# A change to a kernel

A Trainium2 kernel in raw Bass. Each change is traced through the code before it is run; then its result is given, and at the end why.

## The inputs

From the reference program:

~~~python
kernel_name = 'mk_seq_postln_d1_jaxref_r8_8279a6'
~~~

The reference program's inputs, by name, type and shape:

~~~text
L0_attn_hidden_states: float32 [8, 512, 256]
L0_attn_Wq: float32 [256, 256]
L0_attn_Wk: float32 [256, 256]
L0_attn_Wv: float32 [256, 256]
L0_attn_Wo: float32 [256, 256]
L0_attn_Wg1: float32 [8, 256]
L0_attn_Wg2: float32 [256, 8]
L0_attn_o_norm_weight: float32 [8]
L0_ffn_shared_w1: float32 [2, 256, 176]
L0_ffn_shared_b1: float32 [2, 176]
L0_ffn_shared_w2: float32 [2, 176, 256]
L0_ffn_shared_b2: float32 [2, 256]
L0_ffn_routed_w1: float32 [16, 256, 176]
L0_ffn_routed_b1: float32 [16, 176]
L0_ffn_routed_w2: float32 [16, 176, 256]
L0_ffn_routed_b2: float32 [16, 256]
L0_ffn_centroids: float32 [16, 256]
L0_ffn_bias: float32 [16]
~~~

## The kernel

This version passes the check below. Parts that the changes do not touch are left out, as marked.

~~~python
from contextlib import ExitStack
import concourse.bass as bass
from concourse import mybir
from concourse.alu_op_type import AluOpType as ALU
ACT = mybir.ActivationFunctionType
AX = mybir.AxisListType
F32 = mybir.dt.float32
F16 = mybir.dt.float16
BF16 = mybir.dt.bfloat16
I32 = mybir.dt.int32
P = 128
B, S, D = 8, 512, 256
H, HD = 32, 8
CHUNK, TOPK = 32, 4
NCH = S // CHUNK
NT = S // P
KT = D // P
CPT = P // CHUNK
KORDER = (0, 1, 3, 2)
HG = 4
NG = H // HG
SLOTS = 4
HW = 64
CR = SLOTS * HD
QW = D + D + D + HD
NE, NS, DF, KR = 16, 2, 176, 4
FS, FR = NS * DF, NE * DF
NSH = 3
CHUNKS = [(0, P), (P, P), (2 * P, FS - 2 * P)] + [(FS + P * i, P) for i in range(FR // P)]
NC = len(CHUNKS)
SCALE = HD ** -0.5
BIG = 1e30
PAD = -3e38
CHOSEN = 3e38
TOPW = NCH + 5
UNIT = 2.0 ** 15
OFF = 2.0 ** 15
ROOT = 0x5F3759DF
MOFF = {3: 0, 2: 512, 0: 896, 1: 1024}
POFF = {0: 0, 1: 512, 3: 896, 2: 1024}
SW = 1280
NU = 5
TU = NG * NU
RING = 2
PAIRS = ((0, 1, 0, 1, 0), (2, 1, 0, 2, 1), (0, 1, 2, 0, 1), (2, 0, 1, 2, 1))
BACK = ((2, 2, 2, 2, 2), (3, 3, 3, 3, 3), (3, 2, 4, 3, 3), (3, 3, 3, 3, 2))
C_FIRST, C_TOPK, C_MAX, C_BIAS = (0, 3), (3, 11), (11, 23), (23, 25)
MAX_STEPS = 2
MU = TU // MAX_STEPS
MC = (C_MAX[1] - C_MAX[0]) // MAX_STEPS
DEALT = [(c, part) for c in range(MC) for part in range(8)]
def dealt(u):
    return DEALT[u * len(DEALT) // MU:(u + 1) * len(DEALT) // MU]
C_ID, C_COS, C_SIN, C_AVG, C_BM, C_GM, C_SM, C_ONW, C_RB, C_B1 = 0, 128, 144, 160, 164, 180, 244, 308, 309, 325
C_W = C_B1 + NC
H_ID, H_IND, H_W = 0, 128, 192
G_ID, G_CQ, G_W = 0, 128, 384
ROW_G1 = 64
GP = 2 * NE + NS
def build(nc, xT_d, x_d, wa_d, wg2_d, wo_d, w1_d, w2_d, cent_d, b2_d, cf_d, ch_d, cg_d, one_d, out_d):
    with ExitStack() as ctx:
        def sb(name, shape, dt=F32):
            return ctx.enter_context(nc.sbuf_tensor(name, shape, dt))
        def sem(name):
            return ctx.enter_context(nc.semaphore(name))
        W1 = sb("W1", [P, 2, KT, FS + FR], F16)
        W2 = sb("W2", [P, 2, NC, D], F16)
        WA = sb("WA", [P, KT, QW])
        WO = sb("WO", [P, KT, D])
        CENT = sb("CENT", [P, 2, KT, NE], F16)
        ROWS = sb("ROWS", [P, FR], F16)
        WG2 = ROWS[ROW_G1:ROW_G1 + HD, 0:2 * D].bitcast(F32)
        onehot = ROWS[0:GP, :]
        CF = sb("CF", [P, C_W])
        CH = sb("CH", [P, H_W], F16)
        CG = sb("CG", [P, G_W], BF16)
        xT = sb("xT", [P, KT, S])
        UK = sb("UK", [P, 6144])
        UQ = sb("UQ", [P, HG * SW])
        EK = UK[:, 0:4096].bitcast(F16).rearrange("p (t h w) -> p t h w", t=NT, h=H)
        rot = UK[:, 4096:6144].rearrange("p (t c) -> p t c", t=NT)
        EQ = UQ[:, 0:4096].bitcast(F16).rearrange("p (t h w) -> p t h w", t=NT, h=H)
        PT = (UK[:, 0:HG * SW].rearrange("p (h w) -> p h w", h=HG),
              UQ[:, :].rearrange("p (h w) -> p h w", h=HG))
        ropeb = sb("ropeb", [P, 2 * D])
        KB = ropeb[:, :].rearrange("p (k d) -> p k d", k=KT)
        osb = ropeb
        v = sb("v", [P, NT, D])
        x = v
        qT = sb("qT", [P, KT, S])
        eg = qT[:, :, :].rearrange("p k s -> p (k s)").rearrange("p (t d) -> p t d", t=NT)
        gmask = sb("gmask", [P, H, TOPW])
        rep = sb("rep", [P, H, TOPW])
        cbias = sb("cbias", [P, NT, H, NCH], F16)
        qET = sb("qET", [P, H // 2, S], F16)
        qf = qET[:, :, :].rearrange("p a s -> p (a s)").bitcast(F32)
        aT = qf[:, 0:1024].rearrange("p (k s) -> p k s", k=KT)
        kz = sb("kz", [P, H // 2, S], F16)
        CM = sb("CM", [P, H, SW // CHUNK])
        cmf = CM[:, :, :].rearrange("p h c -> p (h c)")
        top8 = cmf[:, 0:H * 8].rearrange("p (h e) -> p h e", h=H)
        otok = cmf[:, 0:NT * 2 * HG * (HD + 1)].rearrange("p (t h d) -> p t h d", t=NT, h=2 * HG)
        sq = cmf[:, 512:512 + NT * 2 * HG * HD].rearrange("p (t h d) -> p t h d", t=NT, h=2 * HG)
        vst = sb("vst", [P, 2, NT, HG, HD + 1])
        repf = rep[:, :, :].rearrange("p h w -> p (h w)")
        ms, ry, rt = (repf[:, n * NT * H:(n + 1) * NT * H] for n in range(3))
        st6 = repf[:, 3 * NT * H:3 * NT * H + NT * 6].rearrange("p (t s) -> p t s", t=NT)
        mv = repf[:, 3 * NT * H + NT * 6:3 * NT * H + NT * 8].rearrange("p (t s) -> p t s", t=NT)
        x1n = sb("x1n", [P, NT, D])
        x1T = sb("x1T", [P, 2, KT, S], F16)
        er = sb("er", [P, NT, NE])
        CENTF = er[:, 0:KT, :]
        sc = sb("sc", [P, NT, TOPW])
        rtop = sb("rtop", [P, NT, 8])
        rrep = sb("rrep", [P, NT, TOPW])
        gat = er
        negm = rtop[:, :, :].rearrange("p t e -> p (t e)")
        gsum = sb("gsum", [P, NT])
        gsp = sb("gsp", [P, NT, GP], F16)
        GR = sb("GR", [P, S])
        g1T = GR[ROW_G1:ROW_G1 + HD, :]
        gTp = GR[0:GP, 0:S // 2].bitcast(F16)
        B2 = GR[0:GP, S // 2:S].bitcast(F16).rearrange("p (e d) -> p e d", e=2)
        hr = sb("hr", [P, 2, S])
        B2F = hr[0:GP, 0, 0:D]
        hp = sb("hp", [P, 2, 2, S], F16)
        PS = ctx.enter_context(nc.psum_tensor("PS", [P, 8, 512], F32))
        PSH = PS[:, :, :].bitcast(F16)
        BK_H, BK_G, BK_Y = 4, 5, 6
        BK_PV, BK_OT = 4, 5
        ident = CF[:, C_ID:C_ID + P]
        cos = CF[:, C_COS:C_COS + 16].rearrange("p (t f) -> p t f", t=NT)
        sin = CF[:, C_SIN:C_SIN + 16].rearrange("p (t f) -> p t f", t=NT)
        avg = CF[:, C_AVG:C_AVG + CPT]
        bmask = CF[:, C_BM:C_BM + 16]
        gm_c = CF[:, C_GM:C_GM + 64].rearrange("p (t n) -> p t n", t=NT)
        sm_c = CF[:, C_SM:C_SM + 64].rearrange("p (t n) -> p t n", t=NT)
        onw = CF[:, C_ONW:C_ONW + 1]
        rbias = CF[:, C_RB:C_RB + NE]
        b1 = CF[:, C_B1:C_B1 + NC]
        identh = CH[:, H_ID:H_ID + P]
        ind = CH[:, H_IND:H_IND + 64].rearrange("p (t n) -> p t n", t=NT)
        identb = CG[:, G_ID:G_ID + P]
        causal_q = CG[:, G_CQ:G_CQ + 2 * P]
        s_const = sem("s_const")
        s_small = sem("s_small")
        s_w = [sem(f"s_w{n}") for n in range(4)]
        s_init = sem("s_init")
        s_one = sem("s_one")
        act_w = sem("act_w")
        dve_w = sem("dve_w")
        s_xT = sem("s_xT")
        s_x = sem("s_x")
        s_out = sem("s_out")
        pe_proj = sem("pe_proj")
# ... lines 156 to 162 left out
        dve_kb = sem("dve_kb")
        pe_gate = sem("pe_gate")
        dve_gm = sem("dve_gm")
        pe_ek = sem("pe_ek")
        act_kz = sem("act_kz")
# ... lines 168 to 177 left out
        act_eg = sem("act_eg")
# ... lines 179 to 186 left out
        dve_on = sem("dve_on")
# ... lines 188 to 207 left out
        dve_out = sem("dve_out")
        def settled_wait(eng, which, count):
            if not isinstance(count, int):
                count = eng.to_reg(count)
                eng.wait_ge(s_one, 1)
            eng.wait_ge(which, count)
        block = ctx.enter_context(nc.Block())
        N_CONST, N_SMALL = 4, 5
        @block.sync
        def _(sp):
# ... lines 218 to 233 left out
            def load_xT(b):
                sp.dma_start(xT[:, :, :], xT_d[bass.ds(b, 1)].rearrange("o (k p) s -> p (o k) s", p=P)).then_inc(s_xT, 16)
            def load_x(b):
                settled_wait(sp, pool_v, (b + 1) * NG + 1)
                sp.dma_start(x[:, :, :], x_d[bass.ds(b, 1)].rearrange("o (t p) d -> p (o t) d", p=P)).then_inc(s_x, 16)
            def store(b):
                settled_wait(sp, dve_out, (b + 1) * NT)
                sp.dma_start(out_d[bass.ds(b, 1)].rearrange("o (t p) d -> p (o t) d", p=P), x1n[:, :, :]).then_inc(s_out, 16)
            sp.wait_ge(pe_g1, 1)
            load_xT(1)
            load_x(0)
            for b in range(1, B - 1):
                settled_wait(sp, pe_g1, b + 1)
                load_xT(b + 1)
                store(b - 1)
# ... lines 249 to 254 left out
        def _(pe):
# ... lines 256 to 260 left out
            def project_v(b, j):
                if j == 0:
                    pe.wait_ge(s_xT, 16 * b + 16)
                for k in range(KT):
                    pe.matmul(PS[:, BK_Y + j // 2, (j % 2) * D:(j % 2 + 1) * D], xT[:, k, j * P:(j + 1) * P],
                              WA[:, k, 2 * D:3 * D], start=(k == 0), stop=(k == KT - 1))
            def project_qk(b, j):
                for k in range(KT):
                    mm = pe.matmul(PS[:, j, :], xT[:, k, j * P:(j + 1) * P], WA[:, k, 0:2 * D],
                                   start=(k == 0), stop=(k == KT - 1))
                mm.then_inc(pe_proj, 1)
            def project(b, first, last):
                for j in range(first, last):
                    project_v(b, j)
                    project_qk(b, j)
            def rank_rows(b):
                pe.wait_ge(act_v, 2 * b + 2)
                for k in range(KT):
                    mm = pe.matmul(PS[ROW_G1:ROW_G1 + HD, BK_Y, :], WA[:, k, 3 * D:QW], xT[:, k, :], start=(k == 0),
                                   stop=(k == KT - 1), tile_position=(0, ROW_G1))
                mm.then_inc(pe_g1, 1)
            def transpose_q(b, first, last):
                for m in range(KT):
                    for j in range(first, last):
                        mm = pe.transpose(PS[:, m, j * P:(j + 1) * P], rot[:, j, m * P:(m + 1) * P], ident)
                    if last == NT:
                        mm.then_inc(pe_qT, 1)
            def chunk_means(b, first, last):
                for j in range(first, last):
                    for m in range(KT):
                        mm = pe.matmul(PS[:, BK_Y + 1, D + m * NCH + j * CPT:D + m * NCH + (j + 1) * CPT],
                                       rot[:, j, D + m * P:D + (m + 1) * P], avg, start=True, stop=True)
                if last == NT:
                    mm.then_inc(pe_km, 1)
            def chunk_gates(b):
                pe.wait_ge(act_qT, (b + 1) * KT)
                pe.wait_ge(dve_kb, (b + 1) * KT)
                for j, bank in ((1, 3), (2, 0), (3, 1)):
                    for m in range(KT):
                        mm = pe.matmul(PS[:, bank, m * D:(m + 1) * D], qT[:, m, j * P:(j + 1) * P], KB[:, m, :],
                                       start=True, stop=True)
                    mm.then_inc(pe_gate, 1)
            def stack(E, bank, g, done):
                for j in range(NT):
                    for pr in range(2):
                        mm = pe.transpose(PSH[:, bank, pr * S + j * P:pr * S + (j + 1) * P],
                                          E[:, j, bass.ds(g * HG + 2 * pr, 2), :].rearrange("p h w -> p (h w)"), identh)
                mm.then_inc(done, 1)
# ... lines 309 to 349 left out
            def x1_transpose(m):
                pe.wait_ge(dve_ln, (m + 1) * NT)
                for k in range(KT):
                    for j in range(NT):
                        mm = pe.transpose(PS[:, 4 + k, j * P:(j + 1) * P], x1n[:, j, k * P:(k + 1) * P], ident)
                    mm.then_inc(pe_x1T, 1)
            def router(m):
                pe.wait_ge(dve_z, 2 * m + 1)
                pe.wait_ge(act_x1T, (m + 1) * KT)
                pe.wait_ge(dve_x1T, (m + 1) * KT)
                pe.wait_ge(act_g1, min(m + 2, B) if isinstance(m, int) else m + 2)
                for j in range(NT):
                    for n, (k, a, c) in enumerate((k, a, c) for k in range(KT) for a, c in ((0, 0), (0, 1), (1, 0))):
                        mm = pe.matmul(PS[:, BK_Y, j * NE:(j + 1) * NE], x1T[:, a, k, j * P:(j + 1) * P], CENT[:, c, k, :],
                                       start=(n == 0), stop=(n == 3 * KT - 1))
                mm.then_inc(pe_rt, 1)
            def gate_rows(m):
                settled_wait(pe, dve_g, m + 1)
                for j in range(NT):
                    mm = pe.transpose(PSH[0:GP, BK_Y + 1, j * P:(j + 1) * P], gsp[:, j, :], identh)
                mm.then_inc(pe_gT, 1)
            def open_outputs(m):
                pe.wait_ge(act_gT, m + 1)
                for j in range(NT):
                    for e in range(2):
                        pe.matmul(PS[:, BK_Y + j // 2, (j % 2) * D:(j % 2 + 1) * D], gTp[:, j * P:(j + 1) * P], B2[:, e, :],
                                  start=(j % 2 == 0 and e == 0), stop=False, skip_group_check=True)
            def hidden_cols(c):
                return CHUNKS[c] if isinstance(c, int) else (FS + (c - NSH) * P, P)
            def up(m, c, part):
                f0, w = hidden_cols(c)
                if part == 0:
# ... lines 382 to 388 left out
            def gate_of(m, c):
                pe.wait_ge(dve_h, m * (NC - NSH) + c - NSH + 1)
                pe.matmul(PS[:, BK_G, :], onehot[:, bass.ds((c - NSH) * P, P)], gTp, start=True, stop=True).then_inc(pe_h, 1)
            def down(m, c, slot, j):
                w = hidden_cols(c)[1]
# ... lines 394 to 402 left out
            def turn(b, m, more):
# ... lines 404 to 432 left out
                pe.wait_ge(act_g1, b + 1)
                settled_wait(pe, dve_gm, b * 3 + 1)
                for i in range(NG // 2):
                    for u in range(2):
# ... lines 437 to 451 left out
                if m is None:
                    pe.wait_ge(s_init, 2)
                settled_wait(pe, dve_gm, (b + 1) * 3)
                for i in range(MAX_STEPS):
                    for u in range(MU):
# ... lines 457 to 478 left out
                def restack(j):
                    settled_wait(pe, dve_bias, b * NT + j + 1)
                    if j >= 2:
                        pe.wait_ge(act_eq2, b * 2 * NT + 2 * (j - 1))
                    elif j == 1:
                        pe.wait_ge(act_eg, 2 * b + 2)
                    for n in range(2):
                        for pr in range(8):
                            mm = pe.transpose(PSH[:, (2, 0)[j % 2] + n, pr * P:(pr + 1) * P],
                                              EQ[:, j, 16 * n + 2 * pr:16 * n + 2 * pr + 2, :].rearrange("p h w -> p (h w)"), identh)
                        mm.then_inc(pe_eq2, 1)
                def late_down(c):
                    for j in range(NT):
                        down(m, c, c % 2, j)
# ... lines 493 to 504 left out
                if m is not None:
                    late_down(NC - 2)
                    late_down(NC - 1)
                settled_wait(pe, act_eq2, (b + 1) * 2 * NT)
                def unit(g, gs, d):
                    pe.wait_ge(act_p, b * TU + g * NU + d + 1 + RING - BACK[gs][d])
                    if gs == 1 and d == 0 and m is not None:
                        pe.wait_ge(dve_z, 2 * m + 3)
                    key_unit(g, PAIRS[gs][d], d)
# ... lines 514 to 525 left out
                def to_tokens(g):
                    n = b * NG + g
                    pe.wait_ge(dve_o, n + 1 + 1)
                    pe.wait_ge(dve_otok, n + 1)
                    for j in range(NT):
                        mm = pe.transpose(PS[:, BK_OT, j * P:(j + 1) * P], osb[:, j * P:(j + 1) * P], ident)
                    mm.then_inc(pe_oT, 1)
                def group(g, gs):
                    for d in range(3):
                        unit(g, gs, d)
                    if gs > 1:
                        to_tokens(g - 2)
                    for t in range(NT):
                        outputs(g - 1, gs - 1, t)
                        if t + 3 < NU:
                            unit(g, gs, t + 3)
# ... lines 542 to 557 left out
                if more:
                    project(b + 1, 1, NT - 1)
                pe.wait_ge(dve_on, (b + 1) * (NG // 2))
                for k in range(KT):
                    for j in range(NT):
# ... lines 563 to 595 left out
        def _(act):
            for credit in (act_kz, act_eq, act_h):
                act.sem_inc(credit, 1)
            act.wait_ge(s_const, 16 * N_CONST)
            nc.scalar.activation(hr[:, 1, 0:1], CF[:, 0:1], ACT.Exp).then_inc(act_p, RING)
            for n in range(2):
                act.wait_ge(s_w[n], 16)
                nc.scalar.activation(W1[:, 0, n, :], (UK, UQ)[n][:, 0:FS + FR], ACT.Copy).then_inc(act_w, 1)
            def high_w2(n):
                c0, c1 = ((0, 13), (13, NC))[n]
                act.wait_ge(s_w[n + 2], 16)
                src = qf if n == 0 else kz[:, :, :].rearrange("p a s -> p (a s)").bitcast(F32)
                nc.scalar.activation(W2[:, 0, c0:c1, :].rearrange("p c n -> p (c n)"), src[:, 0:(c1 - c0) * D],
                                     ACT.Copy).then_inc(act_w, 1)
            def relu(m, c, slot):
                w = CHUNKS[c][1] if isinstance(c, int) else P
                act.wait_ge(pe_h, m * NC + c + 1)
                act.wait_ge(pool_hp, m * NC + c + 1)
                bias = b1[0:w, c:c + 1] if isinstance(c, int) else b1[:, bass.ds(c, 1)]
                nc.scalar.activation(hr[0:w, slot, :], PS[0:w, BK_H, :], ACT.Relu, bias=bias).then_inc(act_h, 1)
            def high(m, c, slot):
                w = CHUNKS[c][1] if isinstance(c, int) else P
                if isinstance(c, int) and c < NSH:
                    act.wait_ge(act_h, m * NC + c + 2)
                else:
                    act.wait_ge(dve_h, m * (NC - NSH) + c - NSH + 2)
                act.wait_ge(pe_y, m * NC + c + 1)
                nc.scalar.activation(hp[0:w, slot, 0, :], hr[0:w, slot, :], ACT.Copy).then_inc(s_high, 1)
            def chunks(m, first, last):
                for c in range(first, last):
                    relu(m, c, c % 2)
                    high(m, c, c % 2)
            def x1T_parts(m):
                for k in range(KT):
                    act.wait_ge(pe_x1T, m * KT + k + 1)
                    if k == 0:
                        act.wait_ge(pe_y, m * NC + 2)
                    nc.scalar.activation(x1T[:, 0, k, :], PS[:, 4 + k, :], ACT.Copy).then_inc(act_x1T, 1)
            def route(m):
                act.wait_ge(pe_rt, m + 1)
                nc.scalar.activation(er[:, :, :].rearrange("p t e -> p (t e)"), PS[:, BK_Y, 0:NT * NE], ACT.Exp,
                                     scale=-1.0).then_inc(act_rt, 1)
            def gate_rows(m):
                act.wait_ge(pe_gT, m + 1)
                nc.scalar.activation(gTp, PSH[0:GP, BK_Y + 1, 0:S], ACT.Copy).then_inc(act_gT, 1)
            def stack_high(b, first, last):
                for j in range(first, last):
                    act.wait_ge(dve_rope, b * NT + j + 1)
                    if j == 0:
                        act.wait_ge(pe_pv, b * NG + 2)
                    for E, c0, s0, step in ((EQ, 0, 0, 1), (EK, D, 0, 2)):
                        src = rot[:, j, c0:c0 + D].rearrange("p (h d) -> p h d", h=H).unsqueeze(2).to_broadcast([P, H, 2, HD])
                        dst = E[:, j, :, 0:CR].rearrange("p h (s d) -> p h s d", s=SLOTS)[:, :, s0:s0 + step + 1:step, :]
                        nc.scalar.activation(dst, src, ACT.Copy).then_inc(act_e, 1)
            def copy_v(b):
                for i in range(2):
                    act.wait_ge(pe_proj, b * NT + 2 * i + 2)
                    if i == 0:
                        act.wait_ge(dve_x1, 2 * b + 1)
                    nc.scalar.activation(v[:, 2 * i:2 * i + 2, :].rearrange("p t d -> p (t d)"), PS[:, BK_Y + i, :],
                                         ACT.Copy).then_inc(act_v, 1)
            def turn(b, m, more):
# ... lines 658 to 673 left out
                for i in range(0, NG // 2):
                    for u in range(2):
                        n = b * NG + i * 2 + u
                        if m is not None:
                            c = i * 2 + C_TOPK[0] + u
                            relu(m, c, (C_TOPK[0] + u) % 2)
                        act.wait_ge(pe_ek, n + 1)
                        nc.scalar.activation(kz[:, bass.ds(i * 4 + u * 2, 2), :],
                                             PSH[:, 2, :].rearrange("p (a s) -> p a s", a=2), ACT.Copy).then_inc(act_kz, 1)
                        act.wait_ge(pe_eq, n + 1)
                        nc.scalar.activation(qET[:, bass.ds(i * 4 + u * 2, 2), :],
                                             PSH[:, 3, :].rearrange("p (a s) -> p a s", a=2), ACT.Copy).then_inc(act_eq, 1)
                if m is not None:
                    for i in range(0, MAX_STEPS):
                        for u in range(MC):
                            c = i * MC + C_MAX[0] + u
                            relu(m, c, (C_MAX[0] + u) % 2)
                            high(m, c, (C_MAX[0] + u) % 2)
                for i in range(2):
                    act.wait_ge(pe_g, 2 * b + i + 1)
                    nc.scalar.activation(eg[:, 2 * i:2 * i + 2, :].rearrange("p t d -> p (t d)"), PS[:, i, :], ACT.Exp,
                                         scale=-1.0).then_inc(act_eg, 1)
                act.wait_ge(pe_mx, (b + 1) * TU + 1)
                for j in range(NT):
                    if m is not None and j == 0:
                        relu(m, NC - 2, NC % 2)
                    if m is not None and j == 3:
                        high(m, NC - 1, (NC - 1) % 2)
                    for n in range(2):
                        act.wait_ge(pe_eq2, (b * NT + j) * 2 + n + 1)
                        nc.scalar.activation(qET[:, 8 * n:8 * n + 8, j * P:(j + 1) * P],
                                             PSH[:, (2, 0)[j % 2] + n, :].rearrange("p (a s) -> p a s", a=8),
                                             ACT.Copy).then_inc(act_eq2, 1)
                    if m is not None and j == 1:
                        relu(m, NC - 1, (NC - 1) % 2)
                        high(m, NC - 2, NC % 2)
                def probabilities(g, gs):
                    for d in range(NU):
                        act.wait_ge(pe_sc, b * TU + g * NU + d + 1)
                        if d == 0:
                            act.wait_ge(pe_pv, b * NG + g + 1)
                        bank = (0, 2, BK_Y)[PAIRS[gs][d]]
                        src = PS[:, bank:bank + 2, :]
                        if d < HG:
                            o = 512 * (d // 2)
                            dst = PT[gs % 2][:, 2 * (d % 2):2 * (d % 2) + 2, o:o + 512]
                        else:
                            dst = PT[gs % 2].rearrange("p (a e) w -> p e a w", e=2)[:, :, :, 1024:SW]
                            src = src.rearrange("p e (a w) -> p e a w", a=2)
                        nc.scalar.activation(dst, src, ACT.Exp, scale=SCALE).then_inc(act_p, 1)
                probabilities(0, 0)
                probabilities(1, 1)
# ... lines 726 to 755 left out
        def _(pool):
# ... lines 757 to 764 left out
            def low(m, c, slot):
                w = CHUNKS[c][1] if isinstance(c, int) else P
                pool.wait_ge(s_high, m * NC + c + 1)
                nc.gpsimd.tensor_tensor(hp[0:w, slot, 1, :], hr[0:w, slot, :], hp[0:w, slot, 0, :],
                                        ALU.subtract).then_inc(pool_hp, 1)
            def turn(b, m):
                settled_wait(pool, pe_pv, b * NG + 2)
                nc.gpsimd.memset(EQ[:, :, :, CR:HW].bitcast(F32), 0.0)
                nc.gpsimd.memset(EK[:, :, :, CR + NCH:HW].bitcast(F32), 0.0)
                for j in range(NT):
                    nc.gpsimd.tensor_scalar(EK[:, j, :, CR:CR + NCH], ind[:, j:j + 1, :].to_broadcast([P, H, NCH]),
                                            1.0, 0.0, ALU.mult, ALU.add)
                    for n, (E, c0, hi, lo, step) in enumerate(((EQ, 0, 0, 2, 1), (EK, D, 0, 1, 2))):
                        pool.wait_ge(act_e, (b * NT + j) * 2 + n + 1)
                        src = rot[:, j, c0:c0 + D].rearrange("p (h d) -> p h d", h=H).unsqueeze(2).to_broadcast([P, H, 2, HD])
                        e4 = E[:, j, :, 0:CR].rearrange("p h (s d) -> p h s d", s=SLOTS)
                        ins = nc.gpsimd.tensor_tensor(e4[:, :, lo:lo + step + 1:step, :], src,
                                                      e4[:, :, hi:hi + step + 1:step, :], ALU.subtract)
                    ins.then_inc(pool_e, 1)
                if m is not None:
                    for c in range(*C_FIRST):
                        low(m, c, c % 2)
                    for (first, last), steps in ((C_TOPK, NG // 2), (C_MAX, MAX_STEPS)):
                        n = (last - first) // steps
                        pool.drain()
                        for i in range(0, steps):
                            for u in range(n):
                                low(m, i * n + first + u, (first + u) % 2)
                    for c in range(*C_BIAS):
                        low(m, c, c % 2)
                def stage(g, gs):
                    settled_wait(pool, pe_pv, b * NG + g + 1)
                    vg = v[:, :, bass.ds(g * HG * HD, HG * HD)].rearrange("p t (h d) -> p t h d", h=HG)
                    ones = vst[:, gs % 2, :, :, HD:HD + 1].to_broadcast([P, NT, HG, HD])
                    nc.gpsimd.tensor_tensor(vst[:, gs % 2, :, :, 0:HD], vg, ones, ALU.mult).then_inc(pool_v, 1)
                def causal(g, gs):
                    for n, t in enumerate(KORDER):
                        if n != 2:
                            settled_wait(pool, act_p, b * TU + g * NU + (2, HG, HG, NU)[n] + RING)
                        block = PT[gs % 2][:, :, POFF[t]:POFF[t] + P]
                        nc.gpsimd.affine_select(block, block, [[0, HG], [1, P]], ALU.is_ge, zero, base=0,
                                                channel_multiplier=-1).then_inc(pool_p, 1)
                settled_wait(pool, act_v, (b + 1) * 2)
                stage(0, 0)
                for i in range(0, NG // 2 - 1):
                    for u in range(2):
                        causal(i * 2 + u, u)
                        stage(i * 2 + u + 1, u + 1)
                causal(NG - 2, 0)
                stage(NG - 1, 1)
                causal(NG - 1, 1)
            turn(0, None)
            for b in range(1, B - 1):
                turn(b, b - 1)
            turn(B - 1, B - 2)
            for c in range(NC):
                low(B - 1, c, c % 2)
        @block.vector
        def _(dve):
            for credit in (dve_x1, dve_z, dve_o, dve_otok, dve_h):
                dve.sem_inc(credit, 1)
            dve.sem_inc(dve_cm, RING)
            dve.wait_ge(s_const, 16 * N_CONST)
            nc.vector.memset(gmask[:, :, NCH:TOPW], PAD)
            nc.vector.memset(PS[:, BK_PV, :], 0.0)
            nc.vector.memset(gsp[:, :, 2 * NE:GP], 1.0)
            nc.vector.memset(sc[:, :, NE:TOPW], PAD)
            nc.vector.tensor_tensor(rep[:, :, 0:NCH], gm_c[:, 0:1, :].to_broadcast([P, H, NCH]),
                                    sm_c[:, 0:1, :].to_broadcast([P, H, NCH]), ALU.max)
            dve.drain()
            nc.vector.tensor_scalar(cbias[:, 0], rep[:, :, 0:NCH], -OFF, None, ALU.max).then_inc(s_init, 1)
            def low_w2(n):
                c0, c1 = ((0, 13), (13, NC))[n]
                dve.wait_ge(act_w, n + 3)
                src = qf if n == 0 else kz[:, :, :].rearrange("p a s -> p (a s)").bitcast(F32)
                nc.vector.tensor_tensor(W2[:, 1, c0:c1, :].rearrange("p c n -> p (c n)"), src[:, 0:(c1 - c0) * D],
                                        W2[:, 0, c0:c1, :].rearrange("p c n -> p (c n)"), ALU.subtract).then_inc(dve_w, 1)
            def link(ins):
                dve.drain()
                return ins
            def gated(m, c, slot, split=False):
                dve.wait_ge(pe_h, m * NC + c + 1)
                dve.wait_ge(act_h, m * NC + c + 2)
                nc.vector.tensor_tensor(hr[:, slot, :], hr[:, slot, :], PS[:, BK_G, :], ALU.mult).then_inc(dve_h, 1)
                if split:
                    dve.drain()
                    dve.wait_ge(pe_y, m * NC + c + 1)
                    nc.vector.tensor_copy(hp[:, slot, 0, :], hr[:, slot, :]).then_inc(s_high, 1)
            def root_guess(n):
                a, y, t = ms[:, 0:n], ry[:, 0:n], rt[:, 0:n]
                link(nc.vector.tensor_scalar(t.bitcast(I32), a.bitcast(I32), 1, None, ALU.logical_shift_right))
                link(nc.vector.tensor_scalar(y.bitcast(I32), t.bitcast(I32), -1.0, float(ROOT), ALU.mult, ALU.add))
            def newton(n, steps):
                a, y, t = ms[:, 0:n], ry[:, 0:n], rt[:, 0:n]
                for _ in range(steps):
                    link(nc.vector.tensor_tensor(t, y, y, ALU.mult))
                    link(nc.vector.scalar_tensor_tensor(out=t, in0=t, scalar=-0.5, in1=a, op0=ALU.mult, op1=ALU.mult))
                    link(nc.vector.scalar_tensor_tensor(out=y, in0=t, scalar=1.5, in1=y, op0=ALU.add, op1=ALU.mult))
            def layernorm(src, dst, done):
# ... lines 864 to 872 left out
                for j in range(NT):
                    nc.vector.tensor_scalar(dst[:, j, :], src[:, j, :], mv[:, j, 0:1], ry[:, j:j + 1],
                                            ALU.subtract, ALU.mult).then_inc(done, 1)
            def x1T_parts(m):
                for k in range(KT):
                    dve.wait_ge(act_x1T, m * KT + k + 1)
                    nc.vector.tensor_tensor(x1T[:, 1, k, :], PS[:, 4 + k, :], x1T[:, 0, k, :], ALU.subtract).then_inc(dve_x1T, 1)
            def route(m, b=None):
                dve.wait_ge(act_rt, m + 1)
# ... lines 882 to 899 left out
                link(nc.vector.tensor_copy(gsp[:, :, 0:NE], gat[:, :, :]))
                nc.vector.tensor_tensor(gsp[:, :, NE:2 * NE], gat[:, :, :], gsp[:, :, 0:NE], ALU.subtract).then_inc(dve_g, 1)
            def finish(m):
                dve.wait_ge(pe_y, (m + 1) * NC + 2)
                for i in range(2):
                    xs = x1n[:, 2 * i:2 * i + 2, :].rearrange("p t d -> p (t d)")
                    nc.vector.scalar_tensor_tensor(out=xs, in0=xs, scalar=2.0, in1=PS[:, BK_Y + i, :],
                                                   op0=ALU.mult, op1=ALU.add).then_inc(dve_z, 1)
                dve.drain()
                layernorm(x1n, x1n, dve_out)
                dve.drain()
            def rope(b, first, last):
                for j in range(first, last):
                    dve.wait_ge(pe_proj, b * NT + j + 1)
                    t = PS[:, j, :].rearrange("p (h u f) -> p h u f", h=2 * H, u=2)
                    o = rot[:, j, :].rearrange("p (h u f) -> p h u f", h=2 * H, u=2)
                    w = ropeb[:, :].rearrange("p (h u f) -> p h u f", h=2 * H, u=2)
                    cj = cos[:, j:j + 1, :].unsqueeze(2).to_broadcast([P, 2 * H, 2, HD // 2])
                    sj = sin[:, j:j + 1, :].unsqueeze(2).to_broadcast([P, 2 * H, 2, HD // 2])
                    nc.vector.tensor_tensor(w, t, sj, ALU.mult)
                    link(nc.vector.tensor_tensor(o, t, cj, ALU.mult))
                    nc.vector.tensor_tensor(o[:, :, 0, :], o[:, :, 0, :], w[:, :, 1, :], ALU.subtract)
                    nc.vector.tensor_tensor(o[:, :, 1, :], o[:, :, 1, :], w[:, :, 0, :], ALU.add).then_inc(dve_rope, 1)
                    dve.drain()
            def block_diagonal(b):
                dve.wait_ge(pe_km, b + 1 + 1)
                for k in range(KT):
                    nc.vector.tensor_tensor(
                        KB[:, k, :].rearrange("p (h n) -> p h n", n=NCH),
                        PS[:, BK_Y + 1, D + k * NCH:D + (k + 1) * NCH].unsqueeze(1).to_broadcast([P, 16, NCH]),
                        bmask.unsqueeze(2).to_broadcast([P, 16, NCH]), ALU.mult).then_inc(dve_kb, 1)
            def best(b, j, bank):
                dve.wait_ge(pe_gate, b * 3 + j + 1)
                nc.vector.tensor_tensor(gmask[:, :, 0:NCH], PS[:, bank, :].rearrange("p (h n) -> p h n", n=NCH),
                                        gm_c[:, j:j + 1, :].to_broadcast([P, H, NCH]), ALU.add).then_inc(dve_gm, 1)
                dve.drain()
                for h in range(H):
                    nc.vector.max(top8[:, h, :], gmask[:, h, 0:NCH])
                dve.drain()
            def mark():
                link(nc.vector.memset(top8[:, :, TOPK - 1:8], PAD))
                for h in range(H):
                    nc.vector.match_replace(rep[:, h, :], top8[:, h, :], gmask[:, h, :], CHOSEN)
            def select(j):
                dve.drain()
                link(nc.vector.scalar_tensor_tensor(out=cbias[:, j], in0=rep[:, :, 0:NCH], scalar=BIG,
                                                    in1=sm_c[:, j:j + 1, :].to_broadcast([P, H, NCH]),
                                                    op0=ALU.is_le, op1=ALU.mult))
            def turn(b, m, more):
                rope(b, 2, 3)
                if m is not None:
                    x1T_parts(m)
                rope(b, 3, NT)
                if m is not None:
                    route(m, b)
                else:
                    low_w2(0)
                    block_diagonal(b)
                    low_w2(1)
                    dve.wait_ge(act_w, 6)
                    nc.vector.tensor_tensor(CENT[:, 1], CENTF[:, :, :], CENT[:, 0], ALU.subtract).then_inc(dve_w, 1)
                    nc.vector.tensor_tensor(B2[:, 1, :], B2F, B2[:, 0, :], ALU.subtract).then_inc(dve_w, 1)
                    nc.vector.tensor_scalar(WO[:, :, :], WO[:, :, :], onw, None, ALU.mult).then_inc(dve_w, 1)
                waiting = iter(range(*C_TOPK) if m is not None else ())
                def gate_next():
                    for c in waiting:
                        gated(m, c, c % 2, split=True)
                        break
                best(b, 1, 3)
                mark()
                select(1)
                gate_next()
                for j, bank in ((2, 0), (3, 1)):
                    best(b, j, bank)
                    gate_next()
                    mark()
                    gate_next()
                    select(j)
                    gate_next()
                for _ in range(*C_TOPK):
                    gate_next()
                settled_wait(dve, pe_gate, (b + 1) * 3 + 1)
                for i in range(0, MAX_STEPS):
                    for u in range(MU):
                        dve.wait_ge(pe_mx, b * TU + i * MU + u + 1 + 1)
                        h0, d = (i * (NG // MAX_STEPS) + u // NU) * HG, u % NU
                        src = PS[:, 2 * (u % RING):2 * (u % RING) + 2, :].rearrange("p e (c k) -> p e c k", k=CHUNK)
                        if d < HG:
                            dst = CM[:, bass.ds(h0 + 2 * (d % 2), 2), 16 * (d // 2):16 * (d // 2) + 16]
                        else:
                            dst = CM[:, bass.ds(h0, HG), 32:40].rearrange("p (a e) c -> p e a c", e=2)
                            src = src.rearrange("p e (a c) k -> p e a c k", a=2)
                        nc.vector.tensor_reduce(dst, src, AX.X, ALU.max).then_inc(dve_cm, 1)
                        for cc, part in dealt(u - 1) if m is not None and u else ():
                            if part == 3:
                                gated(m, i * MC + C_MAX[0] + cc, (C_MAX[0] + cc) % 2)
                dve.drain()
                for j in range(NT):
                    w = CPT * (j + 1)
                    link(nc.vector.scalar_tensor_tensor(out=rep[:, :, 0:w], in0=cbias[:, j, :, 0:w], scalar=UNIT,
                                                        in1=CM[:, :, MOFF[j] // CHUNK:MOFF[j] // CHUNK + w],
                                                        op0=ALU.mult, op1=ALU.add))
                    link(nc.vector.tensor_reduce(negm[:, :], rep[:, :, 0:w], AX.X, ALU.max, negate=True))
                    if j == 0:
                        dve.wait_ge(pe_eq, (b + 1) * NG)
                    nc.vector.scalar_tensor_tensor(out=EQ[:, j, :, CR:CR + NCH],
                                                   in0=negm[:, :].unsqueeze(2).to_broadcast([P, H, NCH]), scalar=1.0 / UNIT,
                                                   in1=cbias[:, j], op0=ALU.mult, op1=ALU.add).then_inc(dve_bias, 1)
                    dve.drain()
                    if m is not None and j >= 2:
                        gated(m, C_BIAS[0] + j - 2, (C_BIAS[0] + j - 2) % 2)
                def sigmoid(i):
                    settled_wait(dve, act_eg, b * 2 + i + 1)
                    e2 = eg[:, 2 * i:2 * i + 2, :].rearrange("p t d -> p (t d)")
                    link(nc.vector.tensor_scalar(e2, e2, 1.0, None, ALU.add))
                    link(nc.vector.reciprocal(e2, e2))
                sigmoid(0)
                if m is not None:
                    finish(m)
                def copy_outputs(g):
                    dve.wait_ge(pe_pv, b * NG + g + 1 + 2)
                    nc.vector.tensor_copy(osb[:, :], PS[:, BK_PV, :]).then_inc(dve_o, 1)
                def keep(g, u):
                    dve.wait_ge(pe_oT, b * NG + g + 1 + 1)
                    nc.vector.tensor_copy(otok[:, :, u * HG:(u + 1) * HG, :],
                                          PS[:, BK_OT, :].rearrange("p (t h d) -> p t h d", t=NT, h=HG)[:, :, :, 0:HD + 1]
                                          ).then_inc(dve_otok, 1)
                def two_groups(i, last):
                    w = 2 * HG * HD
                    eg_i = eg[:, :, bass.ds(i * w, w)]
                    keep(i * 2, 0)
                    copy_outputs(i * 2 + 1)
                    keep(i * 2 + 1, 1)
                    dve.drain()
                    u8, s1 = otok[:, :, :, 0:HD], otok[:, :, :, HD]
                    tok = lambda t: t[:, 0:NT * 2 * HG].rearrange("p (t h) -> p t h", t=NT)
                    nc.vector.tensor_tensor(sq, u8, u8, ALU.mult)
                    link(nc.vector.tensor_tensor(tok(rt), s1, s1, ALU.mult))
                    link(nc.vector.tensor_reduce(tok(ms), sq, AX.X, ALU.add))
                    link(nc.vector.scalar_tensor_tensor(out=tok(ms), in0=tok(rt), scalar=HD * 1e-6, in1=tok(ms),
                                                        op0=ALU.mult, op1=ALU.add))
                    root_guess(NT * 2 * HG)
                    newton(NT * 2 * HG, 1)
                    if not last:
                        copy_outputs(i * 2 + 2)
                    newton(NT * 2 * HG, 2)
                    link(nc.vector.tensor_tensor(sq, u8, tok(ry).unsqueeze(3).to_broadcast([P, NT, 2 * HG, HD]), ALU.mult))
                    eg_4 = eg_i.rearrange("p t (h d) -> p t h d", d=HD)
                    link(nc.vector.scalar_tensor_tensor(out=eg_4, in0=sq, scalar=HD ** 0.5, in1=eg_4,
                                                        op0=ALU.mult, op1=ALU.mult).then_inc(dve_on, 1))
                copy_outputs(0)
                sigmoid(1)
                for i in range(0, NG // 2 - 1):
                    two_groups(i, False)
                two_groups(NG // 2 - 1, True)
                if more:
                    rope(b + 1, 0, 2)
                if m is not None:
                    settled_wait(dve, s_out, 16 * m + 32)
                dve.wait_ge(s_x, 16 * b + 16)
                for i in range(2):
                    dve.wait_ge(pe_att, 2 * b + i + 1)
                    nc.vector.tensor_tensor(x1n[:, 2 * i:2 * i + 2, :].rearrange("p t d -> p (t d)"), PS[:, 4 + i, :],
                                            x[:, 2 * i:2 * i + 2, :].rearrange("p t d -> p (t d)"), ALU.add).then_inc(dve_x1, 1)
                dve.drain()
                layernorm(x1n, x1n, dve_ln)
            rope(0, 0, 2)
            for n in range(2):
                dve.wait_ge(act_w, n + 1)
                nc.vector.tensor_tensor(W1[:, 1, n, :], (UK, UQ)[n][:, 0:FS + FR], W1[:, 0, n, :], ALU.subtract).then_inc(dve_w, 1)
            turn(0, None, True)
            for b in range(1, B - 1):
                turn(b, b - 1, True)
            turn(B - 1, B - 2, False)
            m = B - 1
            x1T_parts(m)
            route(m)
            for c in range(NSH, NC):
                gated(m, c, c % 2, split=True)
            finish(m)
def kernel(**inputs):
# ... lines 1081 to 1087 left out
    cf = np.zeros((P, C_W), f32)
    p = np.arange(P)
    cf[:, C_ID:C_ID + P] = np.eye(P, dtype=f32)
    inv_freq = f32(1.0) / np.power(f32(10000.0), np.arange(0, HD, 2, dtype=f32) / f32(HD))
    freqs = np.arange(S, dtype=f32)[:, None] * inv_freq[None, :].astype(f32)
    tab = lambda t: t.astype(f32).reshape(NT, P, HD // 2).transpose(1, 0, 2).reshape(P, -1)
    cf[:, C_COS:C_COS + 16] = tab(np.cos(freqs))
    cf[:, C_SIN:C_SIN + 16] = tab(np.sin(freqs))
    cf[:, C_AVG:C_AVG + CPT] = (p[:, None] // CHUNK == np.arange(CPT)) / f32(CHUNK)
    cf[:, C_BM:C_BM + 16] = p[:, None] // HD == np.arange(16)
    own = (np.arange(NT)[None, :, None] * CPT + p[:, None, None] // CHUNK)
    n = np.arange(NCH)[None, None, :]
    cf[:, C_GM:C_GM + 64] = np.where(n < own, 0.0, -BIG).reshape(P, -1)
    cf[:, C_SM:C_SM + 64] = np.where(n == own, 0.0, -OFF).reshape(P, -1)
    ch = np.zeros((P, H_W), np.float16)
    ch[:, H_ID:H_ID + P] = np.eye(P)
    ch[:, H_IND:H_IND + 64] = np.where(n == own, UNIT, 0.0).reshape(P, -1)
    cg = np.zeros((P, G_W), f32)
    cg[:, G_ID:G_ID + P] = np.eye(P)
    cg[:, G_CQ:G_CQ + 2 * P] = np.tile(np.where(p[None, :] > p[:, None], -BIG, 0.0), 2)
    one = np.zeros((GP, FR), np.float16)
    one[0:2 * NE] = np.tile((np.arange(FR) // DF)[None, :] == np.arange(NE)[:, None], (2, 1))
    cf[:, C_ONW] = np.tile(a["attn_o_norm_weight"], P // HD)
    cf[:, C_RB:C_RB + NE] = a["ffn_bias"][None, :]
    b1 = np.concatenate([a["ffn_shared_b1"].reshape(-1), a["ffn_routed_b1"].reshape(-1)])
    w2f = np.concatenate([a["ffn_shared_w2"].reshape(-1, D), a["ffn_routed_w2"].reshape(-1, D)])
    w2 = np.zeros((NC * P, D), f32)
    for c, (f0, m) in enumerate(CHUNKS):
        cf[0:m, C_B1 + c] = b1[f0:f0 + m]
        w2[c * P:c * P + m] = w2f[f0:f0 + m]
    cols = lambda w: w.transpose(1, 0, 2).reshape(D, -1)
    arrays = {
        "in_xT": x.transpose(0, 2, 1),
# ... lines 1121 to 1128 left out
        "in_cf": cf,
        "in_ch": ch,
        "in_cg": cg.astype(ml_dtypes.bfloat16),
        "in_one": one,
# ... lines 1133 to 1135 left out
    args = [nc.dram_tensor(key, val.shape, mybir.dt.from_np(val.dtype), kind="ExternalInput").ap()
            for key, val in arrays.items()]
    args.append(nc.dram_tensor("out", (B, S, D), F32, kind="ExternalOutput").ap())
# ... lines 1139 to 1141 left out
~~~

## The check

Each version is built for the chip and then run in the instruction-level simulator with its race detector on. The run must end, and the outputs must be finite and agree with the reference within bounds. A version can fail by a data race, a semaphore race, a deadlock, NaN or inf, wrong values, a read of memory that it has not written, or a refusal by the build. The simulator fills memory that was never written with NaN and refuses most reads of bytes that still belong to an earlier tile.

## Change 1, to the kernel above

~~~diff
--- before.py
+++ after.py
@@ -53,7 +53,7 @@
     return DEALT[u * len(DEALT) // MU:(u + 1) * len(DEALT) // MU]
 C_ID, C_COS, C_SIN, C_AVG, C_BM, C_GM, C_SM, C_ONW, C_RB, C_B1 = 0, 128, 144, 160, 164, 180, 244, 308, 309, 325
 C_W = C_B1 + NC
-H_ID, H_IND, H_W = 0, 128, 192
+H_ID, H_IND, H_RST, H_SM, H_W = 0, 128, 192, 704, 768
 G_ID, G_CQ, G_W = 0, 128, 384
 ROW_G1 = 64
 GP = 2 * NE + NS
@@ -89,7 +89,9 @@
         x = v
         qT = sb("qT", [P, KT, S])
         eg = qT[:, :, :].rearrange("p k s -> p (k s)").rearrange("p (t d) -> p t d", t=NT)
-        gmask = sb("gmask", [P, H, TOPW])
+        gmask = sb("gmask", [P, H, NCH])
+        flag = sb("flag", [P, 3, H, NCH], F16)
+        want = sb("want", [P, 3, H])
         rep = sb("rep", [P, H, TOPW])
         cbias = sb("cbias", [P, NT, H, NCH], F16)
         qET = sb("qET", [P, H // 2, S], F16)
@@ -140,6 +142,8 @@
         b1 = CF[:, C_B1:C_B1 + NC]
         identh = CH[:, H_ID:H_ID + P]
         ind = CH[:, H_IND:H_IND + 64].rearrange("p (t n) -> p t n", t=NT)
+        inner = CH[:, H_RST:H_RST + H * NCH]
+        sm_h = CH[:, H_SM:H_SM + 64].rearrange("p (t n) -> p t n", t=NT)
         identb = CG[:, G_ID:G_ID + P]
         causal_q = CG[:, G_CQ:G_CQ + 2 * P]
         s_const = sem("s_const")
@@ -683,6 +687,8 @@
                         act.wait_ge(pe_eq, n + 1)
                         nc.scalar.activation(qET[:, bass.ds(i * 4 + u * 2, 2), :],
                                              PSH[:, 3, :].rearrange("p (a s) -> p a s", a=2), ACT.Copy).then_inc(act_eq, 1)
+                        if m is not None:
+                            high(m, c, (C_TOPK[0] + u) % 2)
                 if m is not None:
                     for i in range(0, MAX_STEPS):
                         for u in range(MC):
@@ -691,8 +697,8 @@
                             high(m, c, (C_MAX[0] + u) % 2)
                 for i in range(2):
                     act.wait_ge(pe_g, 2 * b + i + 1)
-                    nc.scalar.activation(eg[:, 2 * i:2 * i + 2, :].rearrange("p t d -> p (t d)"), PS[:, i, :], ACT.Exp,
-                                         scale=-1.0).then_inc(act_eg, 1)
+                    nc.scalar.activation(eg[:, 2 * i:2 * i + 2, :].rearrange("p t d -> p (t d)"), PS[:, i, :], ACT.Tanh,
+                                         scale=0.5).then_inc(act_eg, 1)
                 act.wait_ge(pe_mx, (b + 1) * TU + 1)
                 for j in range(NT):
                     if m is not None and j == 0:
@@ -825,7 +831,6 @@
                 dve.sem_inc(credit, 1)
             dve.sem_inc(dve_cm, RING)
             dve.wait_ge(s_const, 16 * N_CONST)
-            nc.vector.memset(gmask[:, :, NCH:TOPW], PAD)
             nc.vector.memset(PS[:, BK_PV, :], 0.0)
             nc.vector.memset(gsp[:, :, 2 * NE:GP], 1.0)
             nc.vector.memset(sc[:, :, NE:TOPW], PAD)
@@ -928,23 +933,31 @@
                         KB[:, k, :].rearrange("p (h n) -> p h n", n=NCH),
                         PS[:, BK_Y + 1, D + k * NCH:D + (k + 1) * NCH].unsqueeze(1).to_broadcast([P, 16, NCH]),
                         bmask.unsqueeze(2).to_broadcast([P, 16, NCH]), ALU.mult).then_inc(dve_kb, 1)
-            def best(b, j, bank):
-                dve.wait_ge(pe_gate, b * 3 + j + 1)
-                nc.vector.tensor_tensor(gmask[:, :, 0:NCH], PS[:, bank, :].rearrange("p (h n) -> p h n", n=NCH),
-                                        gm_c[:, j:j + 1, :].to_broadcast([P, H, NCH]), ALU.add).then_inc(dve_gm, 1)
-                dve.drain()
-                for h in range(H):
-                    nc.vector.max(top8[:, h, :], gmask[:, h, 0:NCH])
-                dve.drain()
-            def mark():
-                link(nc.vector.memset(top8[:, :, TOPK - 1:8], PAD))
-                for h in range(H):
-                    nc.vector.match_replace(rep[:, h, :], top8[:, h, :], gmask[:, h, :], CHOSEN)
+            def best(b, j, bank, part):
+                if part == 0:
+                    dve.wait_ge(pe_gate, b * 3 + j + 1)
+                    nc.vector.tensor_tensor(gmask[:, :, :], PS[:, bank, :].rearrange("p (h n) -> p h n", n=NCH),
+                                            gm_c[:, j:j + 1, :].to_broadcast([P, H, NCH]), ALU.add).then_inc(dve_gm, 1)
+                    dve.drain()
+                for h in range(part * H // 2, (part + 1) * H // 2):
+                    nc.vector.max(top8[:, h, :], gmask[:, h, :])
             def select(j):
                 dve.drain()
-                link(nc.vector.scalar_tensor_tensor(out=cbias[:, j], in0=rep[:, :, 0:NCH], scalar=BIG,
-                                                    in1=sm_c[:, j:j + 1, :].to_broadcast([P, H, NCH]),
-                                                    op0=ALU.is_le, op1=ALU.mult))
+                thr, need, same = want[:, 0, :], want[:, 1, :], want[:, 2, :]
+                eq, under, count = flag[:, 0], flag[:, 1], flag[:, 2]
+                wide = lambda t: t.unsqueeze(2).to_broadcast([P, H, NCH])
+                nc.vector.tensor_scalar(thr, top8[:, :, TOPK - 2], -BIG / 2, None, ALU.max)
+                nc.vector.tensor_tensor(same, top8[:, :, 0], top8[:, :, 2], ALU.is_equal)
+                link(nc.vector.tensor_tensor(need, top8[:, :, 1], top8[:, :, 2], ALU.is_equal))
+                nc.vector.tensor_tensor(eq, gmask[:, :, :], wide(thr), ALU.is_equal)
+                nc.vector.scalar_tensor_tensor(out=need, in0=need, scalar=1.0, in1=same, op0=ALU.add, op1=ALU.add)
+                link(nc.vector.tensor_tensor(under, gmask[:, :, :], wide(thr), ALU.is_lt))
+                link(nc.vector.tensor_tensor(eq[:, :, 0], eq[:, :, 0], need, ALU.subtract))
+                link(nc.vector.tensor_tensor_scan(count.rearrange("p h n -> p (h n)"), inner,
+                                                  eq.rearrange("p h n -> p (h n)"), 0.0, ALU.mult, ALU.add))
+                link(nc.vector.scalar_tensor_tensor(out=eq, in0=count, scalar=0.0, in1=eq, op0=ALU.is_gt, op1=ALU.mult))
+                link(nc.vector.tensor_tensor(under, under, eq, ALU.add))
+                link(nc.vector.tensor_tensor(cbias[:, j], under, sm_h[:, j:j + 1, :].to_broadcast([P, H, NCH]), ALU.mult))
             def turn(b, m, more):
                 rope(b, 2, 3)
                 if m is not None:
@@ -963,20 +976,14 @@
                 waiting = iter(range(*C_TOPK) if m is not None else ())
                 def gate_next():
                     for c in waiting:
-                        gated(m, c, c % 2, split=True)
+                        gated(m, c, c % 2)
                         break
-                best(b, 1, 3)
-                mark()
-                select(1)
-                gate_next()
-                for j, bank in ((2, 0), (3, 1)):
-                    best(b, j, bank)
+                for j, bank in ((1, 3), (2, 0), (3, 1)):
+                    best(b, j, bank, 0)
                     gate_next()
-                    mark()
+                    best(b, j, bank, 1)
                     gate_next()
                     select(j)
-                    gate_next()
-                for _ in range(*C_TOPK):
                     gate_next()
                 settled_wait(dve, pe_gate, (b + 1) * 3 + 1)
                 for i in range(0, MAX_STEPS):
@@ -1008,12 +1015,6 @@
                     dve.drain()
                     if m is not None and j >= 2:
                         gated(m, C_BIAS[0] + j - 2, (C_BIAS[0] + j - 2) % 2)
-                def sigmoid(i):
-                    settled_wait(dve, act_eg, b * 2 + i + 1)
-                    e2 = eg[:, 2 * i:2 * i + 2, :].rearrange("p t d -> p (t d)")
-                    link(nc.vector.tensor_scalar(e2, e2, 1.0, None, ALU.add))
-                    link(nc.vector.reciprocal(e2, e2))
-                sigmoid(0)
                 if m is not None:
                     finish(m)
                 def copy_outputs(g):
@@ -1043,12 +1044,14 @@
                     if not last:
                         copy_outputs(i * 2 + 2)
                     newton(NT * 2 * HG, 2)
-                    link(nc.vector.tensor_tensor(sq, u8, tok(ry).unsqueeze(3).to_broadcast([P, NT, 2 * HG, HD]), ALU.mult))
+                    link(nc.vector.scalar_tensor_tensor(out=sq, in0=u8, scalar=0.5 * HD ** 0.5,
+                                                        in1=tok(ry).unsqueeze(3).to_broadcast([P, NT, 2 * HG, HD]),
+                                                        op0=ALU.mult, op1=ALU.mult))
                     eg_4 = eg_i.rearrange("p t (h d) -> p t h d", d=HD)
-                    link(nc.vector.scalar_tensor_tensor(out=eg_4, in0=sq, scalar=HD ** 0.5, in1=eg_4,
-                                                        op0=ALU.mult, op1=ALU.mult).then_inc(dve_on, 1))
+                    link(nc.vector.scalar_tensor_tensor(out=eg_4, in0=eg_4, scalar=1.0, in1=sq,
+                                                        op0=ALU.add, op1=ALU.mult).then_inc(dve_on, 1))
                 copy_outputs(0)
-                sigmoid(1)
+                dve.wait_ge(act_eg, b * 2 + 2)
                 for i in range(0, NG // 2 - 1):
                     two_groups(i, False)
                 two_groups(NG // 2 - 1, True)
@@ -1102,6 +1105,8 @@
     ch = np.zeros((P, H_W), np.float16)
     ch[:, H_ID:H_ID + P] = np.eye(P)
     ch[:, H_IND:H_IND + 64] = np.where(n == own, UNIT, 0.0).reshape(P, -1)
+    ch[:, H_RST:H_RST + H * NCH] = np.arange(H * NCH) % NCH != 0
+    ch[:, H_SM:H_SM + 64] = np.where(n == own, 0.0, -OFF).reshape(P, -1)
     cg = np.zeros((P, G_W), f32)
     cg[:, G_ID:G_ID + P] = np.eye(P)
     cg[:, G_CQ:G_CQ + 2 * P] = np.tile(np.where(p[None, :] > p[:, None], -BIG, 0.0), 2)
~~~

### Trace

1. The diff, hunk by hunk.
- `H_ID...H_W`: CH grows from 192 to 768 fp16 columns.
- `gmask` shrinks to [P,32,16]; new `flag` (fp16) and `want` (fp32).
- New views `inner` (CH 192..703) and `sm_h` (CH 704..767).
- ACT top-k loop gains `high(m, c, ...)`: hr, hp, `s_high`.
- eg: `Tanh`, scale 0.5, replaces `Exp`.
- The gmask pad memset goes.
- `best` splits in halves, `mark` goes, `select` is rewritten with a scan.
- `gated` loses `split=True` in `turn`; the order of `gate_next` calls changes.
- `sigmoid` goes, with two `act_eg` waits; a wait for `b * 2 + 2` arrives.
- `two_groups` takes over the gate arithmetic.
- The host fills the two new CH ranges.

2. Space. Growth is 1152 (CH) + 3072 (flag) + 384 (want) − 640 (gmask) = 3968 B per partition. The printed tensors add up to 199160 B after the change: the largest are W2 25600, W1 25344, UK 24576, UQ 20480, qET and kz 16384 each. The Trainium skill gives about 208 KiB usable, 212992 B. Some 13.8 KB are left for any small unseen tensor, so the sum is not near the limit.

3. Constants. `H * NCH` = 512, so 192+512 = 704 and 704+64 = 768: the ranges abut. `ch` is made with `H_W` columns and both ranges are filled. DVE has `dve.wait_ge(s_const, 16 * N_CONST)` at its start. The CH load itself is among omitted lines. The stored values 0, 1 and −32768 are exact in fp16.

4. Does the new select pick the same chunks? `gmask` is gate plus 0 or −1e30. Select runs for j = 1..3 only, where `own` is at least 4, so at least four past chunks are real and the clamp −5e29 does not bite. `thr` is the third largest. `need` = 1 + (top1==top3) + (top2==top3), the number of values equal to `thr` that belong to the top three: 1 with no tie, 2 if top2 ties, 3 if all tie.

5. The scan. `inner` is 0 at n = 0 of each head, else 1, so count = inner·previous + eq restarts per head. With `eq[:, :, 0]` lowered by `need`, count[n] is (equals up to n) − need. Example: need 1, equals at n = 2 and n = 5. Count is −1 at 0, 0 at 2, 1 at 5, so only n = 5 is struck, as the first-match replacement did. At n = 0 the count is at most 0, so the altered eq[0] is multiplied by false and gives zero. Then `under + eq` is 1 exactly for unchosen chunks, and times `sm_h` this yields −OFF, or 0 for the own chunk. Masked chunks are below `thr` and also get `sm_h`. The old formula gave the same. All flags are small integers, exact in fp16.

6. Are the DVE read-after-writes fenced? The skill warns that consecutive Vector ops can read stale bytes. Select opens with `dve.drain()`, after both halves of `best`. `thr`, `same`, `need` are followed by the drain in `link`. `eq`, second `need`, `under` are followed by a drain before `eq[:, :, 0]` reads eq and need. Every later op is linked. Between part 0 and part 1 of `best` gmask was already drained. The next `best` overwrites gmask and top8 only after those drains. `top8` lies in CM, whose `tensor_reduce` writes come after the last select.

7. Operands. Every select operand is SBUF, starting at partition 0. The scan takes 512 contiguous elements from `inner` and eq, and writes count, a separate plane. Might the builder object to an fp16 scan output? Nothing printed shows such a test; this remains a residual doubt.

8. How many chunks does `gate_next` serve? Nine calls: 3,4,5 around j=1, 6,7,8 around j=2, 9,10 and one empty. C_TOPK has eight chunks, so none is lost.

9. Who raises `s_high` now? Previously gated(split) did; now ACT's `high(m, c, ...)`, with c = i·2+3+u and slot (3+u)%2 = c%2. Once per chunk, 3..10, so Pool's `s_high >= m*NC+c+1` still counts right. `high` waits `dve_h >= m*22 + c-3 + 2`; with the one credit that is gated(c) done. It waits `pe_y >= m*NC+c+1`, the same wait that the split copy held, so hp's slot is free. relu(c)'s wait on `pool_hp` precedes the hr slot's reuse. In the tail m = 7 DVE still splits, as printed.

10. Can ACT now block itself? ACT's trip is relu(c), kz, qET, high(c). High(c) needs gated(c), which needs relu(c) (earlier on ACT) and `gate_of(c)`, which needs gated(c−1). DVE between gates waits only on `pe_gate`, whose three increments are issued in `chunk_gates`. First trip: c = 3, DVE does best(1, part 0), raising `dve_gm` to release PE's `b * 3 + 1` wait, then gated(3). Middle trip: c = 6 follows select(1) and best(2, part 0), none waiting on ACT. Last: c = 10 precedes select(3).

11. Does PE need high(c) before feeding pe_ek or pe_eq of the same trip? That would take down(c) before that trip's stacks; PE's loop body is partly left out. The printed C_MAX path uses the same relu, high, unsplit gated pattern. No printed line shows a cycle: the next stack needs `act_kz`/`act_eq`, both before high(c).

12. `dve_gm` for j = 2 now comes after gated(5), for j = 3 after gated(8). PE's printed waits are +1 before the loop and (b+1)·3 after it; banks 0 and 1 are guarded by the latter. Stacks evacuate through banks 2 and 3, and bank 3's reader is j = 1. No cycle in what is printed.

13. Gate values. sigmoid(x) = (1 + tanh(x/2))/2. `sq` = u·0.5·√8·ry, then (eg+1)·sq: the factor agrees with the old √8·sigmoid. The first eg reader is in `two_groups`, after `dve.wait_ge(act_eg, b * 2 + 2)`, covering both halves. PE's own `act_eg` wait in `restack` stays. Removing sigmoid's drains: the bias loop has its own `dve.drain()` after each j, so rep is settled before `finish`.

14. The removed memset fed only `gmask[:, :, NCH:TOPW]`, which no longer exists. `rep` is still written over 0:w before its reads.

15. Weighing: no certain fault found. The riskiest new access is ACT's high on hr and hp in the top-k loop, closed by its `dve_h` and `pe_y` waits. The unseen PE body and the fp16 scan leave some doubt. The forecast is a pass.

Verdict before the run: it passes the check (chance of passing: 82 in 100).

### Result

The version passed the check. It also gave the right result on a Trainium2 chip.

## Why change 1 passed

A near version failed with a data race:

~~~text
RaceCondition: Single-core race (core 0)
READ(want) without proper synchronization with prior op WRITE(want) which is DVE instruction #64, but this READ is only synchronized with DVE instructions through #63.
Prior Instruction I-16241 : DVE TensorScalarPtr out=[dt.float32@want_set:[[96, 128], [1, 32]]] in=[dt.float32@CM_set+2:[[1280, 128], [8, 32]], -500000000000000000000000000000] op0=AluOpType.max reverse0=False op1=AluOpType.bypass reverse1=False apply_transpose=False is_tensor_scalar_addr=False is_scalar_tensor_tensor=False is_tensor_tensor_scan=False negate_second_output=False 
[cut]
~~~

From that version to this one:

~~~diff
--- before.py
+++ after.py
@@ -949,8 +949,8 @@
                 nc.vector.tensor_scalar(thr, top8[:, :, TOPK - 2], -BIG / 2, None, ALU.max)
                 nc.vector.tensor_tensor(same, top8[:, :, 0], top8[:, :, 2], ALU.is_equal)
-                nc.vector.tensor_tensor(need, top8[:, :, 1], top8[:, :, 2], ALU.is_equal)
-                link(nc.vector.tensor_tensor(eq, gmask[:, :, :], wide(thr), ALU.is_equal))
+                link(nc.vector.tensor_tensor(need, top8[:, :, 1], top8[:, :, 2], ALU.is_equal))
+                nc.vector.tensor_tensor(eq, gmask[:, :, :], wide(thr), ALU.is_equal)
                 nc.vector.scalar_tensor_tensor(out=need, in0=need, scalar=1.0, in1=same, op0=ALU.add, op1=ALU.add)
-                nc.vector.tensor_tensor(under, gmask[:, :, :], wide(thr), ALU.is_lt)
+                link(nc.vector.tensor_tensor(under, gmask[:, :, :], wide(thr), ALU.is_lt))
                 link(nc.vector.tensor_tensor(eq[:, :, 0], eq[:, :, 0], need, ALU.subtract))
                 link(nc.vector.tensor_tensor_scan(count.rearrange("p h n -> p (h n)"), inner,
~~~

The likeliest place to break is the new `select`, where short Vector operations hand `thr`, `need`, `eq` and `under` to one another through SBUF. The Trainium skill says the per-operation DRAIN makes no same-engine read-after-write safe. The checker's message enforces the same rule: a read needs synchronization with the earlier write even on one engine.

In the near version `need` was not linked, so no drain stood between the write of `thr` and `eq`, which reads `wide(thr)`. The message names the write: a max with -5e29, which is `-BIG / 2`, into `want`. The reader is cut off, but the printed lines leave only `eq`: no other operation reads `want` before the near version's next drain.

Here `link(nc.vector.tensor_tensor(need, ...))` drains after `thr`, `same` and `need`, before `eq` reads. `link` on `under` drains again before `eq[:, :, 0]` reads the second `need`. In the near version that second pair also had no drain between, though no message reached it.

Every later operation in `select` is linked. The skill notes one intervening Vector operation removed the measured staleness, and two stand between `thr` and `eq` in the near version; whether it would fail on a chip is not run.

The other moved piece, `high` on ACT, keeps the `dve_h` and `pe_y` waits that guard hr and hp.

The trace in hindsight. The deciding step is 6: it lists the producers and finds a drain before each consumer, exactly the two drains that the near version lacked; it had a single drain, after `eq`, in their place. Recounted, the numbers hold: 199160 B in step 2, growth of 3968 B, nine `gate_next` calls for eight chunks in step 8. Step 11, and the PE half of steps 10 and 12, rest on left-out lines in PE's `turn`, and step 3's CH load is also unseen; the result settles that no deadlock or unwritten read followed. It also settles step 7's open doubt, since the fp16 scan output was accepted by the build and gave right values on the chip.

To carry over. When one Vector operation is replaced by a chain of small ones through SBUF, list each temporary's writer and first reader and check that a wait on the writer's completion or an explicit drain stands between them, even when other operations lie between.
